# Recommendation top tower: embedding lookups, pairwise feature dots, three-layer MLP

A Trainium2 kernel in raw Bass, and a series of changes to it. Each change is traced through the code, then its result is given.

The kernel looks up 27 embedding features for four tiles of 128 batch rows: 20 tables by indirect DMA and 7 small tables by one-hot matmuls against three BF16 parts of the table. The tensor engine selects, transposes (`turn`), forms pairwise dot products (`gram`), transposes them into layer order and runs three MLP layers. The vector and scalar engines split the tables, build the one-hot operands, evacuate PSUM and apply the activations. Buffers such as `stage`, `part`, `hot` and `turn_ps` rotate through two or three slots. Every cross-engine order is a hand-written semaphore count: each `wait_ge` names how many increments must have arrived.

## The inputs

The reference program's inputs, by name, type and shape:

~~~text
dense_ctx: float32 [512, 16]
ids: int32 [512, 27]
tbl_0: float32 [1000, 128]
tbl_1: float32 [1250, 128]
tbl_2: float32 [125000, 128]
tbl_3: float32 [1250, 128]
tbl_4: float32 [1000, 128]
tbl_5: float32 [12500, 128]
tbl_6: float32 [1000, 128]
tbl_7: float32 [12500, 128]
tbl_8: float32 [1250, 128]
tbl_9: float32 [1250, 128]
tbl_10: float32 [1000, 128]
tbl_11: float32 [1250, 128]
tbl_12: float32 [1250, 128]
tbl_13: float32 [12500, 128]
tbl_14: float32 [1250, 128]
tbl_15: float32 [12500, 128]
tbl_16: float32 [12500, 128]
tbl_17: float32 [1250, 128]
tbl_18: float32 [12500, 128]
tbl_19: float32 [1250, 128]
tbl_20: float32 [12500, 128]
tbl_21: float32 [1250, 128]
tbl_22: float32 [1000, 128]
tbl_23: float32 [12500, 128]
tbl_24: float32 [1000, 128]
tbl_25: float32 [1250, 128]
tbl_26: float32 [1000, 128]
W_top1: float32 [367, 512]
b_top1: float32 [512]
W_top2: float32 [512, 256]
b_top2: float32 [256]
W_top3: float32 [256, 1]
~~~

## The kernel

This version passes the check below.

~~~python
from contextlib import ExitStack
import concourse.bass as bass
from concourse import mybir
F32 = mybir.dt.float32
F16 = mybir.dt.float16
BF16 = mybir.dt.bfloat16
I32 = mybir.dt.int32
U32 = mybir.dt.uint32
ALU = mybir.AluOpType
ACT = mybir.ActivationFunctionType
P = 128
NF = 27
SELECTED = [0, 4, 6, 10, 22, 24, 26]
GATHERED = [f for f in range(NF) if f not in SELECTED]
ORDER = GATHERED + SELECTED
NS = len(SELECTED)
NGA = len(GATHERED)
RP = 125
RP_EVEN = 112
QUADS = 4
QW = P // QUADS
GRP = 4
GROUPS = [(f, min(GRP, NGA - f)) for f in range(0, NGA, GRP)]
NG = len(GROUPS)
EARLY = 2 * NG
STEPS = 4
BLOCKS = [(u, min(STEPS * u + STEPS - 1, NF - 1)) for u in range((NF + STEPS - 1) // STEPS)]
NB = len(BLOCKS)
BASE = [sum(w for _, w in BLOCKS[:u]) for u in range(NB)]
PAIRS = sum(w for _, w in BLOCKS)
JH = QW // 2
PARTS = 3
def dlrm_tower(nc, dense_ctx, ids, tables, w1_steps, w2, b2, w3, out):
    B, ND = dense_ctx.shape
    TILES = B // P
    H1, H2 = w2.shape
    C1, C2 = H1 // P, H2 // P
    K1 = PAIRS + ND + 1
    CH = [tables[f].shape[0] // RP for f in SELECTED]
    CMAX = max(CH)
    with ExitStack() as ctx:
        def sb(name, shape, dt=F32):
            return ctx.enter_context(nc.sbuf_tensor(name, shape, dt))
        def ps(name, shape):
            return ctx.enter_context(nc.psum_tensor(name, shape, F32))
        def sem(name):
            return ctx.enter_context(nc.semaphore(name))
        idx = sb("idx", [P, TILES, NF], I32)
        ident = sb("ident", [P, P])
        ident16 = sb("ident16", [P, P], F16)
        row_no_int = {c: sb(f"row_no_int_{c}", [P, c], I32) for c in sorted(set(CH))}
        row_no = {c: sb(f"row_no_{c}", [P, c]) for c in row_no_int}
        wide_ids = sb("wide_ids", [P, 2, TILES, P], F16)
        stage = sb("stage", [P, 3, CMAX * P])
        part = sb("part", [P, 3, PARTS, CMAX * P], BF16)
        hot = sb("hot", [P, 2, CMAX, B], BF16)
        rows = sb("rows", [P, TILES, NGA, P])
        feats = sb("feats", [P, TILES, P * NF + QW - NF])
        dots = sb("dots", [P, NB * STEPS, QW])
        turned = sb("turned", [P, QUADS, K1])
        pairs = sb("pairs", [K1, STEPS, P])
        w1s = sb("w1s", [K1, STEPS, H1])
        w2s = sb("w2s", [P, C1, H2])
        w3s = sb("w3s", [P, C2])
        b2s = sb("b2s", [P, C2])
        h1 = sb("h1", [P, C1, P])
        h2 = sb("h2", [P, C2, P])
        y = sb("y", [1, B])
        turn_ps = ps("turn_ps", [P, 2, GRP, P])
        dots_ps = ps("dots_ps", [P, 2, 512])
        turned_ps = ps("turned_ps", [P, 2, STEPS, P])
        pairs_ps = ps("pairs_ps", [P, 2, STEPS, P])
        h1_ps = turned_ps
        h2_ps = pairs_ps
        y_ps = turned_ps[0:1, 0, 0, :]
        wide_ps = [turned_ps[:, k].rearrange("p a b -> p (a b)").bitcast(F16)[:, 0:B] for k in range(2)]
        select_ps = [pairs_ps[:, k].rearrange("p a b -> p (a b)") for k in range(2)]
        ids_in = sem("ids_in")
        ident_zero = sem("ident_zero")
        ident_done = sem("ident_done")
        ident16_done = sem("ident16_done")
        row_no_int_done = sem("row_no_int_done")
        row_no_done = sem("row_no_done")
        blank_done = sem("blank_done")
        ones_done = sem("ones_done")
        table_in = [sem(f"table_in_{k}") for k in range(3)]
        weights_in = sem("weights_in")
        dense_in = sem("dense_in")
        rows_in = [[sem(f"rows_in_{t}_{g}") for g in range(NG)] for t in range(TILES)]
        wide_done = sem("wide_done")
        spread_done = sem("spread_done")
        hot_done = sem("hot_done")
        high_done = sem("high_done")
        rest_done = sem("rest_done")
        mid_done = sem("mid_done")
        low_done = sem("low_done")
        select_done = sem("select_done")
        feats_sel = sem("feats_sel")
        turn_done = sem("turn_done")
        feats_dve = sem("feats_dve")
        feats_act = sem("feats_act")
        dots_done = sem("dots_done")
        dots_dve = sem("dots_dve")
        dots_act = sem("dots_act")
        turned_done = sem("turned_done")
        turned_dve = sem("turned_dve")
        turned_act = sem("turned_act")
        pairs_done = sem("pairs_done")
        pairs_dve = sem("pairs_dve")
        pairs_act = sem("pairs_act")
        h1_done = sem("h1_done")
        h1_dve = sem("h1_dve")
        h1_act = sem("h1_act")
        h2_done = sem("h2_done")
        h2_dve = sem("h2_dve")
        h2_act = sem("h2_act")
        y_done = sem("y_done")
        y_copied = sem("y_copied")
        out_done = sem("out_done")
        feats_fb = feats[:, :, 0:P * NF].rearrange("p t (b f) -> p f t b", f=NF)
        N_WEIGHTS = 4
        def lifter(n):
            if n < EARLY:
                return feats_act, n + 1
            late = n - EARLY
            return (feats_dve, late // 2 + 1) if late % 2 == 0 else (feats_act, EARLY + late // 2 + 1)
        def lift(eng, copy, n):
            t, (f, m) = n // NG, GROUPS[n % NG]
            eng.wait_ge(turn_done, n + 1)
            copy(feats_fb[:, f:f + m, t, :], turn_ps[:, n % 2, 0:m, :]).then_inc(lifter(n)[0], 1)
        def move_dots(eng, copy, done, t, h):
            eng.wait_ge(dots_done, 2 * t + h + 1)
            if t > 0:
                eng.wait_ge(turned_done, 2 * t)
            src = dots_ps[:, h, 0:JH * NF].rearrange("p (j m) -> p m j", m=NF)
            copy(dots[:, 0:NF, JH * h:JH * h + JH], src).then_inc(done, 1)
        def move_turned(eng, copy, done, t, h):
            eng.wait_ge(turned_done, 2 * t + h + 1)
            if t > 0:
                eng.wait_ge(pairs_done, 2 * t)
            for u, w in BLOCKS[STEPS * h:STEPS * h + STEPS]:
                src = turned_ps[:, h, u % STEPS, :].rearrange("p (q n) -> p q n", q=QUADS)
                last = copy(turned[:, :, BASE[u]:BASE[u] + w], src[:, :, 0:w])
            last.then_inc(done, 1)
        def move_pairs(eng, copy, done, t, h):
            eng.wait_ge(pairs_done, 2 * t + h + 1)
            if t > 0:
                eng.wait_ge(h1_done, 2 * t)
            src = pairs_ps[0:K1, h, 0:2, :].rearrange("k q (v j) -> k v q j", v=STEPS)
            dst = pairs[:, :, 2 * h * QW:(2 * h + 2) * QW].rearrange("k v (q j) -> k v q j", q=2)
            copy(dst, src).then_inc(done, 1)
        block = ctx.enter_context(nc.Block())
        @block.sync
        def _(sp):
            sp.dma_start(idx[:], ids.rearrange("(t p) f -> p t f", p=P)).then_inc(ids_in, 16)
            for k, f in enumerate(SELECTED):
                if k >= 3:
                    sp.wait_ge(low_done, k - 2)
                table = tables[f].rearrange("(p c) d -> p (c d)", p=RP)
                n = CH[k] * P
                for p0, p1 in ((0, RP_EVEN), (RP_EVEN, RP)):
                    sp.dma_start(stage[p0:p1, k % 3, 0:n], table[p0:p1, :]).then_inc(table_in[k % 3], 16)
            sp.dma_start(w1s[:], w1_steps).then_inc(weights_in, 16)
            sp.dma_start(w2s[:], w2.rearrange("(c p) h -> p c h", p=P)).then_inc(weights_in, 16)
            with nc.allow_non_contiguous_dma(reason="256 words each, once"):
                sp.dma_start(w3s[:], w3.rearrange("(c p) o -> p (c o)", p=P)).then_inc(weights_in, 16)
                sp.dma_start(b2s[:], b2.rearrange("(c p) -> p c", p=P)).then_inc(weights_in, 16)
            sp.wait_ge(ones_done, 1)
            dense = dense_ctx.rearrange("(t q j) e -> t j q e", q=QUADS, j=QW)
            for t in range(TILES):
                if t > 0:
                    sp.wait_ge(pairs_done, 2 * t)
                sp.dma_start(turned[0:QW, :, PAIRS:PAIRS + ND], dense[t]).then_inc(dense_in, 16)
            sp.wait_ge(y_copied, TILES)
            sp.dma_start(out.rearrange("b o -> o b"), y[:]).then_inc(out_done, 16)
            sp.wait_ge(out_done, 16)
        @block.gpsimd
        def _(pool):
            nc.gpsimd.memset(ident[:], 0.0).then_inc(ident_zero, 1)
            pool.wait_ge(ident_zero, 1)
            nc.gpsimd.affine_select(out=ident[:], in_=ident[:], compare_op=ALU.not_equal, fill=1.0, base=0,
                                    pattern=[[-1, P]], channel_multiplier=1).then_inc(ident_done, 1)
            for c in row_no:
                nc.gpsimd.iota(row_no_int[c][:], pattern=[[1, c]], base=0,
                               channel_multiplier=c).then_inc(row_no_int_done, 1)
            pool.wait_ge(ids_in, 16)
            for t in range(TILES):
                for g, (f0, n) in enumerate(GROUPS):
                    for i in range(f0, f0 + n):
                        f = GATHERED[i]
                        nc.gpsimd.indirect_dma_start(
                            rows[:, t, i, :], None, tables[f],
                            bass.IndirectOffsetOnAxis(ap=idx[:, t, f:f + 1].bitcast(U32), axis=0),
                        ).then_inc(rows_in[t][g], 16)
        @block.tensor
        def _(pe):
            def spread(k):
                pe.wait_ge(wide_done, k + 1)
                if k >= 2:
                    pe.wait_ge(hot_done, 2 * (k - 1))
                for t in range(TILES):
                    last = nc.tensor.transpose(wide_ps[k % 2][0:RP, t * P:(t + 1) * P], wide_ids[:, k % 2, t, 0:RP],
                                               ident16[:])
                last.then_inc(spread_done, 1)
            def select(k):
                if k >= 2:
                    pe.wait_ge(feats_sel, k - 1)
                for s in range(PARTS):
                    pe.wait_ge((high_done, mid_done, low_done)[s], k + 1)
                    for c in range(CH[k]):
                        if s == 0 and c == 0:
                            pe.wait_ge(hot_done, 2 * k + 1)
                        if s == 0 and c == CH[k] // 2:
                            pe.wait_ge(hot_done, 2 * k + 2)
                        last = nc.tensor.matmul(select_ps[k % 2], part[0:RP, k % 3, s, c * P:(c + 1) * P],
                                                hot[0:RP, k % 2, c, :], start=(s == 0 and c == 0),
                                                stop=(s == PARTS - 1 and c == CH[k] - 1))
                last.then_inc(select_done, 1)
            def turn(n):
                t, (f, m) = n // NG, GROUPS[n % NG]
                pe.wait_ge(rows_in[t][n % NG], 16 * m)
                if n >= 2:
                    pe.wait_ge(*lifter(n - 2))
                for i in range(m):
                    last = nc.tensor.transpose(turn_ps[:, n % 2, i, :], rows[:, t, f + i, :], ident[:])
                last.then_inc(turn_done, 1)
            def gram(t, h):
                pe.wait_ge(feats_sel, NS)
                pe.wait_ge(*lifter(NG * t + NG - 2))
                pe.wait_ge(*lifter(NG * t + NG - 1))
                if t > 0:
                    pe.wait_ge((dots_dve, dots_act)[h], t)
                for j in range(JH * h, JH * h + JH):
                    at = (j - JH * h) * NF
                    for q in range(QUADS):
                        b = (q * QW + j) * NF
                        last = nc.tensor.matmul(dots_ps[q * QW:(q + 1) * QW, h, at:at + NF],
                                                feats[:, t, b:b + QW], feats[:, t, b:b + NF], start=True, stop=True)
                last.then_inc(dots_done, 1)
            def turn_dots(t):
                pe.wait_ge(dots_dve, t + 1)
                pe.wait_ge(dots_act, t + 1)
                for h in range(2):
                    if t > 0:
                        pe.wait_ge((h1_dve, h1_act)[h], t)
                    for u, _ in BLOCKS[STEPS * h:STEPS * h + STEPS]:
                        src = dots[:, STEPS * u:STEPS * u + STEPS, :].rearrange("p v j -> p (v j)")
                        last = nc.tensor.transpose(turned_ps[:, h, u % STEPS, :], src, ident[:])
                    last.then_inc(turned_done, 1)
            def turn_pairs(t):
                pe.wait_ge(turned_dve, t + 1)
                pe.wait_ge(turned_act, t + 1)
                pe.wait_ge(dense_in, (t + 1) * 16)
                for h in range(2):
                    if t > 0:
                        pe.wait_ge((h2_dve, h2_act)[h], t)
                    for q in (2 * h, 2 * h + 1):
                        last = nc.tensor.transpose(pairs_ps[0:K1, h, q % 2, :], turned[:, q, :], ident[:])
                    last.then_inc(pairs_done, 1)
            def layer1(t):
                pe.wait_ge(pairs_dve, t + 1)
                pe.wait_ge(pairs_act, t + 1)
                if t > 0:
                    pe.wait_ge(y_copied, t)
                for c in range(C1):
                    for v in range(STEPS):
                        k = K1 if v == 0 else PAIRS
                        last = nc.tensor.matmul(h1_ps[:, c // (C1 // 2), c % (C1 // 2), :],
                                                w1s[0:k, v, c * P:(c + 1) * P], pairs[0:k, v, :],
                                                start=(v == 0), stop=(v == STEPS - 1))
                    if (c + 1) % (C1 // 2) == 0:
                        last.then_inc(h1_done, 1)
            def layer2(t):
                pe.wait_ge(h1_dve, t + 1)
                pe.wait_ge(h1_act, t + 1)
                for c in range(C2):
                    for k in range(C1):
                        last = nc.tensor.matmul(h2_ps[:, c, 0, :], w2s[:, k, c * P:(c + 1) * P], h1[:, k, :],
                                                start=(k == 0), stop=(k == C1 - 1))
                    last.then_inc(h2_done, 1)
            def layer3(t):
                pe.wait_ge(h2_dve, t + 1)
                pe.wait_ge(h2_act, t + 1)
                for k in range(C2):
                    last = nc.tensor.matmul(y_ps, w3s[:, k:k + 1], h2[:, k, :], start=(k == 0), stop=(k == C2 - 1))
                last.then_inc(y_done, 1)
            pe.wait_ge(ident16_done, 1)
            spread(0)
            pe.wait_ge(ident_done, 1)
            for k in range(NS):
                if k + 1 < NS:
                    spread(k + 1)
                select(k)
                for n in range(EARLY * k // NS, EARLY * (k + 1) // NS):
                    turn(n)
            pe.wait_ge(blank_done, 1)
            pe.wait_ge(ones_done, 1)
            pe.wait_ge(weights_in, 16 * N_WEIGHTS)
            gram(0, 0)
            gram(0, 1)
            turn_dots(0)
            gram(1, 0)
            turn_pairs(0)
            gram(1, 1)
            layer1(0)
            turn_dots(1)
            layer2(0)
            turn_pairs(1)
            layer3(0)
            layer1(1)
            for n in range(2 * NG, 3 * NG - 1):
                turn(n)
            layer2(1)
            turn(3 * NG - 1)
            layer3(1)
            gram(2, 0)
            gram(2, 1)
            turn_dots(2)
            turn(3 * NG)
            turn_pairs(2)
            turn(3 * NG + 1)
            layer1(2)
            turn(3 * NG + 2)
            layer2(2)
            turn(3 * NG + 3)
            layer3(2)
            turn(4 * NG - 1)
            gram(3, 0)
            gram(3, 1)
            turn_dots(3)
            turn_pairs(3)
            layer1(3)
            layer2(3)
            layer3(3)
        @block.vector
        def _(dve):
            copy = nc.vector.tensor_copy
            def rest(k):
                dve.wait_ge(high_done, k + 1)
                n = CH[k] * P
                nc.vector.tensor_tensor(stage[0:RP, k % 3, 0:n], stage[0:RP, k % 3, 0:n], part[0:RP, k % 3, 0, 0:n],
                                        ALU.subtract).then_inc(rest_done, 1)
            def low(k):
                dve.wait_ge(mid_done, k + 1)
                n = CH[k] * P
                nc.vector.tensor_tensor(part[0:RP, k % 3, 2, 0:n], stage[0:RP, k % 3, 0:n], part[0:RP, k % 3, 1, 0:n],
                                        ALU.subtract).then_inc(low_done, 1)
            def one_hot(k, h):
                if h == 0:
                    dve.wait_ge(spread_done, k + 1)
                    if k >= 2:
                        dve.wait_ge(select_done, k - 1)
                half = CH[k] // 2
                for c in range(h * half, h * half + half):
                    last = nc.vector.tensor_scalar(hot[0:RP, k % 2, c, :], wide_ps[k % 2][0:RP, :],
                                                   row_no[CH[k]][0:RP, c:c + 1], None, ALU.is_equal)
                last.then_inc(hot_done, 1)
            def relu1(t):
                dve.wait_ge(h1_done, 2 * t + 1)
                nc.vector.tensor_scalar_max(h1[:, 0:C1 // 2, :], h1_ps[:, 0, 0:C1 // 2, :], 0.0).then_inc(h1_dve, 1)
            def relu2(t):
                dve.wait_ge(h2_done, 2 * t + 1)
                nc.vector.tensor_scalar(h2[:, 0, :], h2_ps[:, 0, 0, :], b2s[:, 0:1], 0.0,
                                        ALU.add, ALU.max).then_inc(h2_dve, 1)
            def copy_y(t):
                dve.wait_ge(y_done, t + 1)
                copy(y[:, t * P:(t + 1) * P], y_ps).then_inc(y_copied, 1)
            nc.vector.memset(feats[:, :, P * NF:], 0.0)
            nc.vector.memset(dots[:, NF:, :], 0.0)
            nc.vector.memset(turned[:, :, PAIRS:], 0.0).then_inc(blank_done, 1)
            dve.wait_ge(ident_done, 1)
            copy(ident16[:], ident[:]).then_inc(ident16_done, 1)
            dve.wait_ge(blank_done, 1)
            nc.vector.memset(turned[0:QW, :, PAIRS + ND:], 1.0).then_inc(ones_done, 1)
            dve.wait_ge(row_no_int_done, len(row_no))
            for c in row_no:
                copy(row_no[c][:], row_no_int[c][:]).then_inc(row_no_done, 1)
            dve.wait_ge(row_no_done, len(row_no))
            for k in range(NS):
                if k == 0:
                    one_hot(0, 0)
                    rest(0)
                else:
                    rest(k)
                    one_hot(k, 0)
                low(k)
                one_hot(k, 1)
            move_dots(dve, copy, dots_dve, 0, 0)
            move_turned(dve, copy, turned_dve, 0, 0)
            move_dots(dve, copy, dots_dve, 1, 0)
            move_pairs(dve, copy, pairs_dve, 0, 0)
            relu1(0)
            move_turned(dve, copy, turned_dve, 1, 0)
            relu2(0)
            move_pairs(dve, copy, pairs_dve, 1, 0)
            copy_y(0)
            relu1(1)
            for n in range(2 * NG, 3 * NG - 1, 2):
                lift(dve, copy, n)
            relu2(1)
            lift(dve, copy, 3 * NG - 1)
            copy_y(1)
            move_dots(dve, copy, dots_dve, 2, 0)
            move_turned(dve, copy, turned_dve, 2, 0)
            move_pairs(dve, copy, pairs_dve, 2, 0)
            lift(dve, copy, 3 * NG + 1)
            relu1(2)
            relu2(2)
            lift(dve, copy, 3 * NG + 3)
            copy_y(2)
            move_dots(dve, copy, dots_dve, 3, 0)
            move_turned(dve, copy, turned_dve, 3, 0)
            move_pairs(dve, copy, pairs_dve, 3, 0)
            relu1(3)
            relu2(3)
            copy_y(3)
        @block.scalar
        def _(act):
            copy = nc.scalar.copy
            def widen(k):
                if k >= 2:
                    act.wait_ge(spread_done, k - 1)
                f = SELECTED[k]
                copy(wide_ids[:, k % 2, :, :], idx[:, :, f:f + 1].to_broadcast([P, TILES, P])).then_inc(wide_done, 1)
            def high(k):
                act.wait_ge(table_in[k % 3], 32 * (k // 3 + 1))
                if k >= 3:
                    act.wait_ge(select_done, k - 2)
                n = CH[k] * P
                copy(part[0:RP, k % 3, 0, 0:n], stage[0:RP, k % 3, 0:n]).then_inc(high_done, 1)
            def mid(k):
                act.wait_ge(rest_done, k + 1)
                n = CH[k] * P
                copy(part[0:RP, k % 3, 1, 0:n], stage[0:RP, k % 3, 0:n]).then_inc(mid_done, 1)
            def lift_selected(k):
                act.wait_ge(select_done, k + 1)
                copy(feats_fb[:, NGA + k, :, :], select_ps[k % 2].rearrange("p (t b) -> p t b", t=TILES)).then_inc(feats_sel, 1)
            def lift_round(k):
                lift_selected(k)
                for n in range(EARLY * k // NS, EARLY * (k + 1) // NS):
                    lift(act, copy, n)
            def relu1(t):
                act.wait_ge(h1_done, 2 * t + 2)
                nc.scalar.activation(h1[:, C1 // 2:, :], h1_ps[:, 1, 0:C1 // 2, :], ACT.Relu).then_inc(h1_act, 1)
            def relu2(t):
                act.wait_ge(h2_done, 2 * t + 2)
                nc.scalar.activation(h2[:, 1, :], h2_ps[:, 1, 0, :], ACT.Relu, bias=b2s[:, 1:2]).then_inc(h2_act, 1)
            act.wait_ge(ids_in, 16)
            widen(0)
            for k in range(NS):
                if k + 1 < NS:
                    widen(k + 1)
                high(k)
                mid(k)
                if k >= 2:
                    lift_round(k - 2)
            lift_round(NS - 2)
            lift_round(NS - 1)
            move_dots(act, copy, dots_act, 0, 1)
            move_turned(act, copy, turned_act, 0, 1)
            move_pairs(act, copy, pairs_act, 0, 1)
            move_dots(act, copy, dots_act, 1, 1)
            act.wait_ge(weights_in, 16 * N_WEIGHTS)
            relu1(0)
            move_turned(act, copy, turned_act, 1, 1)
            relu2(0)
            move_pairs(act, copy, pairs_act, 1, 1)
            relu1(1)
            for n in range(2 * NG + 1, 3 * NG - 1, 2):
                lift(act, copy, n)
            relu2(1)
            move_dots(act, copy, dots_act, 2, 1)
            move_turned(act, copy, turned_act, 2, 1)
            lift(act, copy, 3 * NG)
            move_pairs(act, copy, pairs_act, 2, 1)
            relu1(2)
            lift(act, copy, 3 * NG + 2)
            relu2(2)
            lift(act, copy, 4 * NG - 1)
            move_dots(act, copy, dots_act, 3, 1)
            move_turned(act, copy, turned_act, 3, 1)
            move_pairs(act, copy, pairs_act, 3, 1)
            relu1(3)
            relu2(3)
def first_layer_rows(nd):
    at = []
    for v in range(STEPS):
        for u, w in BLOCKS:
            m = STEPS * u + v
            for n in range(min(m, w) if m < NF else 0):
                lo, hi = sorted((ORDER[n], ORDER[m]))
                at.append((BASE[u] + n, v, hi * (hi - 1) // 2 + lo))
    return at + [(PAIRS + e, 0, NF * (NF - 1) // 2 + e) for e in range(nd)]
def kernel(**inputs):
    import numpy as np
    import concourse.bacc as bacc
    from concourse.bass_utils import run_bass_kernel_spmd
    nc = bacc.Bacc("TRN2", target_bir_lowering=False, num_devices=1)
    arrays, dram = {}, {}
    def give(name, a):
        a = np.ascontiguousarray(a)
        arrays[f"in_{name}_dram"] = a
        dram[name] = nc.dram_tensor(f"in_{name}_dram", a.shape, mybir.dt.from_np(a.dtype), kind="ExternalInput").ap()
    for name, a in inputs.items():
        if name not in ("W_top1", "b_top1"):
            give(name, a)
    w1 = np.asarray(inputs["W_top1"])
    nd = inputs["dense_ctx"].shape[1]
    steps = np.zeros((PAIRS + nd + 1, STEPS, w1.shape[1]), w1.dtype)
    part, step, row = np.array(first_layer_rows(nd)).T
    steps[part, step] = w1[row]
    steps[-1, 0] = inputs["b_top1"]
    give("w1_steps", steps)
    batch = inputs["ids"].shape[0]
    out = nc.dram_tensor("out_0_dram", (batch, 1), F32, kind="ExternalOutput").ap()
    dlrm_tower(nc, dram["dense_ctx"], dram["ids"], [dram[f"tbl_{f}"] for f in range(NF)], dram["w1_steps"],
               dram["W_top2"], dram["b_top2"], dram["W_top3"], out)
    r = run_bass_kernel_spmd(nc, [arrays], core_ids=[0])
    return r.results[0]["out_0_dram"]
~~~

## The check

Each version is built for the chip and then run in the instruction-level simulator with its race detector on. The run must end, and the outputs must be finite and agree with the reference within bounds. A version can fail by a data race (a PSUM bank conflict among them), a semaphore race, a deadlock, NaN or inf, wrong values, a read of memory that it has not written, or a refusal by the build. The simulator fills memory that was never written with NaN and refuses most reads of bytes that still belong to an earlier tile.

## Change 1, to the kernel above

~~~diff
--- before.py
+++ after.py
@@ -52,10 +52,10 @@
         row_no = {c: sb(f"row_no_{c}", [P, c]) for c in row_no_int}
         wide_ids = sb("wide_ids", [P, 2, TILES, P], F16)
         stage = sb("stage", [P, 3, CMAX * P])
-        part = sb("part", [P, 3, PARTS, CMAX * P], BF16)
+        part = sb("part", [P, 2, PARTS, CMAX * P], BF16)
         hot = sb("hot", [P, 2, CMAX, B], BF16)
         rows = sb("rows", [P, TILES, NGA, P])
-        feats = sb("feats", [P, TILES, P * NF + QW - NF])
+        feats = sb("feats", [P, B * NF + QW - NF])
         dots = sb("dots", [P, NB * STEPS, QW])
         turned = sb("turned", [P, QUADS, K1])
         pairs = sb("pairs", [K1, STEPS, P])
@@ -117,7 +117,7 @@
         y_done = sem("y_done")
         y_copied = sem("y_copied")
         out_done = sem("out_done")
-        feats_fb = feats[:, :, 0:P * NF].rearrange("p t (b f) -> p f t b", f=NF)
+        feats_fb = feats[:, 0:B * NF].rearrange("p (b f) -> p f b", f=NF)
         N_WEIGHTS = 4
         def lifter(n):
             if n < EARLY:
@@ -127,7 +127,7 @@
         def lift(eng, copy, n):
             t, (f, m) = n // NG, GROUPS[n % NG]
             eng.wait_ge(turn_done, n + 1)
-            copy(feats_fb[:, f:f + m, t, :], turn_ps[:, n % 2, 0:m, :]).then_inc(lifter(n)[0], 1)
+            copy(feats_fb[:, f:f + m, t * P:(t + 1) * P], turn_ps[:, n % 2, 0:m, :]).then_inc(lifter(n)[0], 1)
         def move_dots(eng, copy, done, t, h):
             eng.wait_ge(dots_done, 2 * t + h + 1)
             if t > 0:
@@ -212,7 +212,7 @@
                             pe.wait_ge(hot_done, 2 * k + 1)
                         if s == 0 and c == CH[k] // 2:
                             pe.wait_ge(hot_done, 2 * k + 2)
-                        last = nc.tensor.matmul(select_ps[k % 2], part[0:RP, k % 3, s, c * P:(c + 1) * P],
+                        last = nc.tensor.matmul(select_ps[k % 2], part[0:RP, k % 2, s, c * P:(c + 1) * P],
                                                 hot[0:RP, k % 2, c, :], start=(s == 0 and c == 0),
                                                 stop=(s == PARTS - 1 and c == CH[k] - 1))
                 last.then_inc(select_done, 1)
@@ -233,9 +233,9 @@
                 for j in range(JH * h, JH * h + JH):
                     at = (j - JH * h) * NF
                     for q in range(QUADS):
-                        b = (q * QW + j) * NF
+                        b = (t * P + q * QW + j) * NF
                         last = nc.tensor.matmul(dots_ps[q * QW:(q + 1) * QW, h, at:at + NF],
-                                                feats[:, t, b:b + QW], feats[:, t, b:b + NF], start=True, stop=True)
+                                                feats[:, b:b + QW], feats[:, b:b + NF], start=True, stop=True)
                 last.then_inc(dots_done, 1)
             def turn_dots(t):
                 pe.wait_ge(dots_dve, t + 1)
@@ -338,12 +338,12 @@
             def rest(k):
                 dve.wait_ge(high_done, k + 1)
                 n = CH[k] * P
-                nc.vector.tensor_tensor(stage[0:RP, k % 3, 0:n], stage[0:RP, k % 3, 0:n], part[0:RP, k % 3, 0, 0:n],
+                nc.vector.tensor_tensor(stage[0:RP, k % 3, 0:n], stage[0:RP, k % 3, 0:n], part[0:RP, k % 2, 0, 0:n],
                                         ALU.subtract).then_inc(rest_done, 1)
             def low(k):
                 dve.wait_ge(mid_done, k + 1)
                 n = CH[k] * P
-                nc.vector.tensor_tensor(part[0:RP, k % 3, 2, 0:n], stage[0:RP, k % 3, 0:n], part[0:RP, k % 3, 1, 0:n],
+                nc.vector.tensor_tensor(part[0:RP, k % 2, 2, 0:n], stage[0:RP, k % 3, 0:n], part[0:RP, k % 2, 1, 0:n],
                                         ALU.subtract).then_inc(low_done, 1)
             def one_hot(k, h):
                 if h == 0:
@@ -365,7 +365,7 @@
             def copy_y(t):
                 dve.wait_ge(y_done, t + 1)
                 copy(y[:, t * P:(t + 1) * P], y_ps).then_inc(y_copied, 1)
-            nc.vector.memset(feats[:, :, P * NF:], 0.0)
+            nc.vector.memset(feats[:, B * NF:], 0.0)
             nc.vector.memset(dots[:, NF:, :], 0.0)
             nc.vector.memset(turned[:, :, PAIRS:], 0.0).then_inc(blank_done, 1)
             dve.wait_ge(ident_done, 1)
@@ -424,21 +424,17 @@
                 copy(wide_ids[:, k % 2, :, :], idx[:, :, f:f + 1].to_broadcast([P, TILES, P])).then_inc(wide_done, 1)
             def high(k):
                 act.wait_ge(table_in[k % 3], 32 * (k // 3 + 1))
-                if k >= 3:
-                    act.wait_ge(select_done, k - 2)
+                if k >= 2:
+                    act.wait_ge(select_done, k - 1)
                 n = CH[k] * P
-                copy(part[0:RP, k % 3, 0, 0:n], stage[0:RP, k % 3, 0:n]).then_inc(high_done, 1)
+                copy(part[0:RP, k % 2, 0, 0:n], stage[0:RP, k % 3, 0:n]).then_inc(high_done, 1)
             def mid(k):
                 act.wait_ge(rest_done, k + 1)
                 n = CH[k] * P
-                copy(part[0:RP, k % 3, 1, 0:n], stage[0:RP, k % 3, 0:n]).then_inc(mid_done, 1)
+                copy(part[0:RP, k % 2, 1, 0:n], stage[0:RP, k % 3, 0:n]).then_inc(mid_done, 1)
             def lift_selected(k):
                 act.wait_ge(select_done, k + 1)
-                copy(feats_fb[:, NGA + k, :, :], select_ps[k % 2].rearrange("p (t b) -> p t b", t=TILES)).then_inc(feats_sel, 1)
-            def lift_round(k):
-                lift_selected(k)
-                for n in range(EARLY * k // NS, EARLY * (k + 1) // NS):
-                    lift(act, copy, n)
+                copy(feats_fb[:, NGA + k, :], select_ps[k % 2]).then_inc(feats_sel, 1)
             def relu1(t):
                 act.wait_ge(h1_done, 2 * t + 2)
                 nc.scalar.activation(h1[:, C1 // 2:, :], h1_ps[:, 1, 0:C1 // 2, :], ACT.Relu).then_inc(h1_act, 1)
@@ -452,10 +448,13 @@
                     widen(k + 1)
                 high(k)
                 mid(k)
-                if k >= 2:
-                    lift_round(k - 2)
-            lift_round(NS - 2)
-            lift_round(NS - 1)
+                if k > 0:
+                    lift_selected(k - 1)
+                    for n in range(EARLY * (k - 1) // NS, EARLY * k // NS):
+                        lift(act, copy, n)
+            lift_selected(NS - 1)
+            for n in range(EARLY * (NS - 1) // NS, EARLY):
+                lift(act, copy, n)
             move_dots(act, copy, dots_act, 0, 1)
             move_turned(act, copy, turned_act, 0, 1)
             move_pairs(act, copy, pairs_act, 0, 1)
~~~

The change cuts `part` to two slots, stores the `feats` tiles back to back with one shared pad, and lifts each selected table one round earlier. Two things are to be checked: whether `high`'s wait on `select_done` covers every reader of the slot it overwrites, and whether every word of the `QW`-wide `feats` slice that `gram` reads is written and ordered before that read.

From k = 2 on, `high(k)` waits for `select_done` at k - 1, which is the increment on the last matmul of `select(k - 2)`, the previous user of slot `k % 2`. That select waits on `low_done`, and `low` waits on `mid_done`, which waits on `rest_done`. Every reader of the slot is covered.

With tiles back to back, batch row r starts at word 27r, and a 32-word slice takes five words of row r + 1. `gram(0, 1)` reaches into row 128, written by lifts 5 and 6; turn(9), issued earlier, already waited for `feats_act` at 8. `gram(1, 1)` at j = 31, q = 3 has b = 255 * 27 = 6885 and reads up to word 6916. Words 6912 to 6916 are features 0 to 4 of row 256, written by lifts 10 and 11.

Those lifts wait for turns 10 and 11, which the tensor engine issues after `layer1(1)`, behind `gram(1, 1)`. The memset clears only the words after row 511. `move_turned` drops the resulting rows through `src[:, :, 0:w]`, but `gram` has read five words of `feats` that nothing had yet written.

Verdict: it reads memory that it has not written, or goes out of bounds.

Result: the version read memory that it had not written, or went out of bounds.

~~~text
RuntimeError: Attempt to read data for sbuf tensor feats (id: 16) accessed memory that's partially uninitialized
~~~

## Change 2, to the kernel above

~~~diff
--- before.py
+++ after.py
@@ -291,13 +291,14 @@
                 if k + 1 < NS:
                     spread(k + 1)
                 select(k)
-                for n in range(EARLY * k // NS, EARLY * (k + 1) // NS):
+                for n in range((EARLY - 1) * k // NS, (EARLY - 1) * (k + 1) // NS):
                     turn(n)
             pe.wait_ge(blank_done, 1)
             pe.wait_ge(ones_done, 1)
             pe.wait_ge(weights_in, 16 * N_WEIGHTS)
             gram(0, 0)
             gram(0, 1)
+            turn(EARLY - 1)
             turn_dots(0)
             gram(1, 0)
             turn_pairs(0)
@@ -383,8 +384,8 @@
                 else:
                     rest(k)
                     one_hot(k, 0)
-                low(k)
-                one_hot(k, 1)
+                    low(k)
+                    one_hot(k, 1)
             move_dots(dve, copy, dots_dve, 0, 0)
             move_turned(dve, copy, turned_dve, 0, 0)
             move_dots(dve, copy, dots_dve, 1, 0)
@@ -394,12 +395,12 @@
             relu2(0)
             move_pairs(dve, copy, pairs_dve, 1, 0)
             copy_y(0)
+            lift(dve, copy, 2 * NG)
             relu1(1)
-            for n in range(2 * NG, 3 * NG - 1, 2):
-                lift(dve, copy, n)
             relu2(1)
+            lift(dve, copy, 2 * NG + 2)
+            copy_y(1)
             lift(dve, copy, 3 * NG - 1)
-            copy_y(1)
             move_dots(dve, copy, dots_dve, 2, 0)
             move_turned(dve, copy, turned_dve, 2, 0)
             move_pairs(dve, copy, pairs_dve, 2, 0)
@@ -437,7 +438,7 @@
                 copy(feats_fb[:, NGA + k, :, :], select_ps[k % 2].rearrange("p (t b) -> p t b", t=TILES)).then_inc(feats_sel, 1)
             def lift_round(k):
                 lift_selected(k)
-                for n in range(EARLY * k // NS, EARLY * (k + 1) // NS):
+                for n in range((EARLY - 1) * k // NS, (EARLY - 1) * (k + 1) // NS):
                     lift(act, copy, n)
             def relu1(t):
                 act.wait_ge(h1_done, 2 * t + 2)
@@ -457,6 +458,7 @@
             lift_round(NS - 2)
             lift_round(NS - 1)
             move_dots(act, copy, dots_act, 0, 1)
+            lift(act, copy, EARLY - 1)
             move_turned(act, copy, turned_act, 0, 1)
             move_pairs(act, copy, pairs_act, 0, 1)
             move_dots(act, copy, dots_act, 1, 1)
@@ -466,9 +468,9 @@
             relu2(0)
             move_pairs(act, copy, pairs_act, 1, 1)
             relu1(1)
-            for n in range(2 * NG + 1, 3 * NG - 1, 2):
-                lift(act, copy, n)
+            lift(act, copy, 2 * NG + 1)
             relu2(1)
+            lift(act, copy, 2 * NG + 3)
             move_dots(act, copy, dots_act, 2, 1)
             move_turned(act, copy, turned_act, 2, 1)
             lift(act, copy, 3 * NG)
~~~

The change defers the last early `turn` and `lift` past the first `gram` calls, reorders tile 2's lifts, and indents `low(k)` and `one_hot(k, 1)` under the `else`. Two things are to be checked: whether the lift order on both engines can advance against the tensor engine's `turn`, `layer2` and `layer3`, and whether `low_done` and `hot_done` reach every count `select` awaits, with their data written.

The rounds now hold turns and lifts 0 to 8. Turn(9) needs lift(7), from `lift_round(6)`, and lift(9) follows a `move_dots` that needs only `gram(0, 1)`, ahead of turn(9). In tile 2 the tensor engine runs turns 10 to 13, `layer2(1)`, turn(14), `layer3(1)`. Turns 12 and 13 need lifts 10 and 11, both ahead of `relu2(1)`; turn(14) needs lift(12), which follows `relu2(1)` and so needs `layer2(1)` and turn(12), both issued ahead of turn(14). This order advances.

Under the `else`, table 0 gets only `one_hot(0, 0)` and `rest(0)`. `select(0)` waits for `hot_done` at 2 before chunk `CH[k] // 2`. The second increment comes from `one_hot(1, 0)`, which needs `spread(1)`, issued ahead of `select(0)`, and which fills slot 1. The wait passes, and the matmul reads the second half of `hot` slot 0. The next writer of that slot, `one_hot(2, 0)`, waits for `select(0)`, so the bytes were not yet written.

A second fault lies later: `low_done` gets 6 increments and `hot_done` 13, while `select(6)` awaits 7 and 14. `select(0)` meets the unwritten half first.

Verdict: it reads memory that it has not written, or goes out of bounds.

Result: the version read memory that it had not written, or went out of bounds.

~~~text
RuntimeError: Attempt to read data for sbuf tensor hot (id: 14) accessed memory that's uninitialized
~~~

## Change 3, to the kernel above

~~~diff
--- before.py
+++ after.py
@@ -271,13 +271,14 @@
                     if (c + 1) % (C1 // 2) == 0:
                         last.then_inc(h1_done, 1)
             def layer2(t):
-                pe.wait_ge(h1_dve, t + 1)
-                pe.wait_ge(h1_act, t + 1)
-                for c in range(C2):
-                    for k in range(C1):
-                        last = nc.tensor.matmul(h2_ps[:, c, 0, :], w2s[:, k, c * P:(c + 1) * P], h1[:, k, :],
-                                                start=(k == 0), stop=(k == C1 - 1))
-                    last.then_inc(h2_done, 1)
+                for half in range(2):
+                    pe.wait_ge((h1_dve, h1_act)[half], t + 1)
+                    for c in range(C2):
+                        for k in range(half * C1 // 2, (half + 1) * C1 // 2):
+                            last = nc.tensor.matmul(h2_ps[:, c, 0, :], w2s[:, k, c * P:(c + 1) * P], h1[:, k, :],
+                                                    start=(k == 0), stop=(k == C1 - 1))
+                        if half == 1:
+                            last.then_inc(h2_done, 1)
             def layer3(t):
                 pe.wait_ge(h2_dve, t + 1)
                 pe.wait_ge(h2_act, t + 1)
@@ -291,13 +292,14 @@
                 if k + 1 < NS:
                     spread(k + 1)
                 select(k)
-                for n in range(EARLY * k // NS, EARLY * (k + 1) // NS):
+                for n in range((EARLY - 1) * k // NS, (EARLY - 1) * (k + 1) // NS):
                     turn(n)
             pe.wait_ge(blank_done, 1)
             pe.wait_ge(ones_done, 1)
             pe.wait_ge(weights_in, 16 * N_WEIGHTS)
             gram(0, 0)
             gram(0, 1)
+            turn(EARLY - 1)
             turn_dots(0)
             gram(1, 0)
             turn_pairs(0)
@@ -307,12 +309,14 @@
             layer2(0)
             turn_pairs(1)
             layer3(0)
+            turn(2 * NG)
             layer1(1)
-            for n in range(2 * NG, 3 * NG - 1):
-                turn(n)
+            turn(2 * NG + 1)
             layer2(1)
+            turn(2 * NG + 2)
+            layer3(1)
+            turn(2 * NG + 3)
             turn(3 * NG - 1)
-            layer3(1)
             gram(2, 0)
             gram(2, 1)
             turn_dots(2)
@@ -379,12 +383,14 @@
             for k in range(NS):
                 if k == 0:
                     one_hot(0, 0)
+                    one_hot(0, 1)
                     rest(0)
+                    low(0)
                 else:
                     rest(k)
                     one_hot(k, 0)
-                low(k)
-                one_hot(k, 1)
+                    low(k)
+                    one_hot(k, 1)
             move_dots(dve, copy, dots_dve, 0, 0)
             move_turned(dve, copy, turned_dve, 0, 0)
             move_dots(dve, copy, dots_dve, 1, 0)
@@ -437,7 +443,7 @@
                 copy(feats_fb[:, NGA + k, :, :], select_ps[k % 2].rearrange("p (t b) -> p t b", t=TILES)).then_inc(feats_sel, 1)
             def lift_round(k):
                 lift_selected(k)
-                for n in range(EARLY * k // NS, EARLY * (k + 1) // NS):
+                for n in range((EARLY - 1) * k // NS, (EARLY - 1) * (k + 1) // NS):
                     lift(act, copy, n)
             def relu1(t):
                 act.wait_ge(h1_done, 2 * t + 2)
@@ -457,6 +463,7 @@
             lift_round(NS - 2)
             lift_round(NS - 1)
             move_dots(act, copy, dots_act, 0, 1)
+            lift(act, copy, EARLY - 1)
             move_turned(act, copy, turned_act, 0, 1)
             move_pairs(act, copy, pairs_act, 0, 1)
             move_dots(act, copy, dots_act, 1, 1)
@@ -466,9 +473,9 @@
             relu2(0)
             move_pairs(act, copy, pairs_act, 1, 1)
             relu1(1)
-            for n in range(2 * NG + 1, 3 * NG - 1, 2):
-                lift(act, copy, n)
+            lift(act, copy, 2 * NG + 1)
             relu2(1)
+            lift(act, copy, 2 * NG + 3)
             move_dots(act, copy, dots_act, 2, 1)
             move_turned(act, copy, turned_act, 2, 1)
             lift(act, copy, 3 * NG)
~~~

The change splits `layer2` into two halves over `h1`, spreads tile 2's turns between the layers, defers one early turn, and reorders the vector engine's first round. Two things are to be checked: whether the interleaved `h2_ps` groups accumulate intact with each half's `h1` ready, and whether the new `turn` order can advance against the order of `lift`, `relu2` and `copy_y`.

`h2_ps[:, c, 0, :]` moves 4 * 128 fp32 words, 2 KiB, per c, so the two groups sit in different banks. Half 0 may now start before `h1_act` rises; `h2_ps` is `pairs_ps`, and `layer1(t)` has already waited for both of its `move_pairs(t)` readers. The Trainium skill's page "PSUM — Partial Sum Buffer" says a starting matmul clears written-bits only in its own bank. Each group starts at k = 0, in half 0, and half 1 adds. Half 0 reads the `h1` chunks counted by `h1_dve`, half 1 those counted by `h1_act`. `h2_done` rises only in half 1, for bank 0 and then bank 1, matching the two `relu2` waits.

The tensor order is turn(10), `layer1(1)`, turn(11), `layer2(1)`, turn(12), `layer3(1)`, turns 13 and 14. The vector engine runs `relu1(1)`, lifts 10 and 12, `relu2(1)`, lift(14), `copy_y(1)`. Turn(12) needs lift(10); lift(12) needs turn(12), which precedes `layer3(1)`, so `relu2(1)` follows in time. The scalar engine runs lift(11), `relu2(1)`, lift(13). Turns 13 and 14 need lifts 11 and 12.

Deferred turn(9) needs lift(7), and lift(9) sits behind a `move_dots` gated by the earlier `gram(0, 1)`. In the first round `one_hot(0, 1)` needs only `spread(0)`, and `low(0)` follows `rest(0)`. Every wait is met.

Verdict: it passes the check.

Result: the version passed the check.

## Change 4, to the kernel above

~~~diff
--- before.py
+++ after.py
@@ -212,7 +212,7 @@
                             pe.wait_ge(hot_done, 2 * k + 1)
                         if s == 0 and c == CH[k] // 2:
                             pe.wait_ge(hot_done, 2 * k + 2)
-                        last = nc.tensor.matmul(select_ps[k % 2], part[0:RP, k % 3, s, c * P:(c + 1) * P],
+                        last = nc.tensor.matmul(select_ps[k % 2], part[0:RP, k % 2, s, c * P:(c + 1) * P],
                                                 hot[0:RP, k % 2, c, :], start=(s == 0 and c == 0),
                                                 stop=(s == PARTS - 1 and c == CH[k] - 1))
                 last.then_inc(select_done, 1)
@@ -338,12 +338,12 @@
             def rest(k):
                 dve.wait_ge(high_done, k + 1)
                 n = CH[k] * P
-                nc.vector.tensor_tensor(stage[0:RP, k % 3, 0:n], stage[0:RP, k % 3, 0:n], part[0:RP, k % 3, 0, 0:n],
+                nc.vector.tensor_tensor(stage[0:RP, k % 3, 0:n], stage[0:RP, k % 3, 0:n], part[0:RP, k % 2, 0, 0:n],
                                         ALU.subtract).then_inc(rest_done, 1)
             def low(k):
                 dve.wait_ge(mid_done, k + 1)
                 n = CH[k] * P
-                nc.vector.tensor_tensor(part[0:RP, k % 3, 2, 0:n], stage[0:RP, k % 3, 0:n], part[0:RP, k % 3, 1, 0:n],
+                nc.vector.tensor_tensor(part[0:RP, k % 2, 2, 0:n], stage[0:RP, k % 3, 0:n], part[0:RP, k % 2, 1, 0:n],
                                         ALU.subtract).then_inc(low_done, 1)
             def one_hot(k, h):
                 if h == 0:
@@ -424,21 +424,17 @@
                 copy(wide_ids[:, k % 2, :, :], idx[:, :, f:f + 1].to_broadcast([P, TILES, P])).then_inc(wide_done, 1)
             def high(k):
                 act.wait_ge(table_in[k % 3], 32 * (k // 3 + 1))
-                if k >= 3:
-                    act.wait_ge(select_done, k - 2)
+                if k >= 2:
+                    act.wait_ge(select_done, k - 1)
                 n = CH[k] * P
-                copy(part[0:RP, k % 3, 0, 0:n], stage[0:RP, k % 3, 0:n]).then_inc(high_done, 1)
+                copy(part[0:RP, k % 2, 0, 0:n], stage[0:RP, k % 3, 0:n]).then_inc(high_done, 1)
             def mid(k):
                 act.wait_ge(rest_done, k + 1)
                 n = CH[k] * P
-                copy(part[0:RP, k % 3, 1, 0:n], stage[0:RP, k % 3, 0:n]).then_inc(mid_done, 1)
+                copy(part[0:RP, k % 2, 1, 0:n], stage[0:RP, k % 3, 0:n]).then_inc(mid_done, 1)
             def lift_selected(k):
                 act.wait_ge(select_done, k + 1)
                 copy(feats_fb[:, NGA + k, :, :], select_ps[k % 2].rearrange("p (t b) -> p t b", t=TILES)).then_inc(feats_sel, 1)
-            def lift_round(k):
-                lift_selected(k)
-                for n in range(EARLY * k // NS, EARLY * (k + 1) // NS):
-                    lift(act, copy, n)
             def relu1(t):
                 act.wait_ge(h1_done, 2 * t + 2)
                 nc.scalar.activation(h1[:, C1 // 2:, :], h1_ps[:, 1, 0:C1 // 2, :], ACT.Relu).then_inc(h1_act, 1)
@@ -452,10 +448,13 @@
                     widen(k + 1)
                 high(k)
                 mid(k)
-                if k >= 2:
-                    lift_round(k - 2)
-            lift_round(NS - 2)
-            lift_round(NS - 1)
+                if k > 0:
+                    lift_selected(k - 1)
+                    for n in range(EARLY * (k - 1) // NS, EARLY * k // NS):
+                        lift(act, copy, n)
+            lift_selected(NS - 1)
+            for n in range(EARLY * (NS - 1) // NS, EARLY):
+                lift(act, copy, n)
             move_dots(act, copy, dots_act, 0, 1)
             move_turned(act, copy, turned_act, 0, 1)
             move_pairs(act, copy, pairs_act, 0, 1)
~~~

The change uses only two of `part`'s three slots, tightens `high`'s wait on `select_done`, and lifts each selected table and its early groups one round earlier. Two things are to be checked: whether `select(k - 2)` has finished with a `part` slot before `high(k)` overwrites it, and whether the scalar engine's new order can advance against `select`, `turn` and `one_hot`.

All five users of `part`, namely `high`, `mid`, `rest`, `low` and `select`, index `k % 2`. From k = 2, `high(k)` waits for `select_done` at k - 1, the increment of `select(k - 2)`. That select waited for `low_done`, behind `mid_done` and `rest_done`, so no reader of the slot remains. `mid(k)` and `low(k)` write only after `rest_done` and `mid_done`, which follow `high(k)`.

Scalar iteration k runs `widen(k + 1)`, `high(k)`, `mid(k)`, `lift_selected(k - 1)` and the lifts of round k - 1. The rounds are {0}, {1}, {2, 3}, {4}, {5, 6}, {7}, {8, 9}. From n = 2, turn(n) waits for lift(n - 2), which lies in an earlier round: turn(3) of round 2 needs lift(1) of round 1. So round k - 1 needs lifts from iteration k - 1 or before.

`select(k - 1)` needs `one_hot(k - 1, 1)` and `low(k - 1)`, which rest on `spread(k - 1)`, `mid(k - 1)` and `select(k - 3)`. `spread(k)` ahead of it needs `widen(k)`, from iteration k - 1. `high(k)` repeats a count that `lift_selected(k - 2)` already awaited. All waits point backwards.

Verdict: it passes the check.

Result: the version passed the check.

## Change 5, on top of change 3

~~~diff
--- before.py
+++ after.py
@@ -292,7 +292,7 @@
                 if k + 1 < NS:
                     spread(k + 1)
                 select(k)
-                for n in range((EARLY - 1) * k // NS, (EARLY - 1) * (k + 1) // NS):
+                for n in range(EARLY * k // NS, EARLY * (k + 1) // NS):
                     turn(n)
             pe.wait_ge(blank_done, 1)
             pe.wait_ge(ones_done, 1)
@@ -383,14 +383,12 @@
             for k in range(NS):
                 if k == 0:
                     one_hot(0, 0)
-                    one_hot(0, 1)
                     rest(0)
-                    low(0)
                 else:
                     rest(k)
                     one_hot(k, 0)
-                    low(k)
-                    one_hot(k, 1)
+                low(k)
+                one_hot(k, 1)
             move_dots(dve, copy, dots_dve, 0, 0)
             move_turned(dve, copy, turned_dve, 0, 0)
             move_dots(dve, copy, dots_dve, 1, 0)
@@ -400,12 +398,12 @@
             relu2(0)
             move_pairs(dve, copy, pairs_dve, 1, 0)
             copy_y(0)
+            lift(dve, copy, 2 * NG)
             relu1(1)
-            for n in range(2 * NG, 3 * NG - 1, 2):
-                lift(dve, copy, n)
             relu2(1)
+            lift(dve, copy, 2 * NG + 2)
+            copy_y(1)
             lift(dve, copy, 3 * NG - 1)
-            copy_y(1)
             move_dots(dve, copy, dots_dve, 2, 0)
             move_turned(dve, copy, turned_dve, 2, 0)
             move_pairs(dve, copy, pairs_dve, 2, 0)
@@ -443,7 +441,7 @@
                 copy(feats_fb[:, NGA + k, :, :], select_ps[k % 2].rearrange("p (t b) -> p t b", t=TILES)).then_inc(feats_sel, 1)
             def lift_round(k):
                 lift_selected(k)
-                for n in range((EARLY - 1) * k // NS, (EARLY - 1) * (k + 1) // NS):
+                for n in range(EARLY * k // NS, EARLY * (k + 1) // NS):
                     lift(act, copy, n)
             def relu1(t):
                 act.wait_ge(h1_done, 2 * t + 2)
@@ -463,7 +461,6 @@
             lift_round(NS - 2)
             lift_round(NS - 1)
             move_dots(act, copy, dots_act, 0, 1)
-            lift(act, copy, EARLY - 1)
             move_turned(act, copy, turned_act, 0, 1)
             move_pairs(act, copy, pairs_act, 0, 1)
             move_dots(act, copy, dots_act, 1, 1)
@@ -473,9 +470,9 @@
             relu2(0)
             move_pairs(act, copy, pairs_act, 1, 1)
             relu1(1)
-            lift(act, copy, 2 * NG + 1)
+            for n in range(2 * NG + 1, 3 * NG - 1, 2):
+                lift(act, copy, n)
             relu2(1)
-            lift(act, copy, 2 * NG + 3)
             move_dots(act, copy, dots_act, 2, 1)
             move_turned(act, copy, turned_act, 2, 1)
             lift(act, copy, 3 * NG)
~~~

The change returns the early turns and lifts to full `EARLY` rounds, restores the first vector round, and reorders tile 2's lifts on the vector and scalar engines. Two things are to be checked: whether `turn_done` at `n + 1` means that `turn(n)` has filled the slot `lift(n)` reads, and whether the scalar order of `lift(2 * NG + 3)` and `relu2(1)` fits the tensor engine's `turn` and `layer3(1)`.

The version it starts from has `turn(EARLY - 1)` after `gram(0, 1)`, and the diff leaves that call in. The round loop now issues turns 0 to 9 too, so turn(9) runs twice and `turn_done` is 11 before turn(10). From then on a count of n + 1 comes from turn(n - 1).

The second turn(9) writes `turn_ps[:, 1]`, waiting only for its rows and `feats_act` at 8, which is lift(7). Lift(9), the tenth `feats_act` increment, reads that bank once the first turn(9) is done. Between the two calls the tensor engine waits for three setup semaphores, `feats_sel` at 7 and `feats_act` at 4 and 5. `lift_selected(6)`, the seventh, precedes lifts 8 and 9. Nothing orders lift(9)'s read before the write, and the Trainium skill's page "PSUM — Partial Sum Buffer" makes overlapping accesses to one bank and quadrant a collision.

On the scalar engine lift(13) now precedes `relu2(1)`, which `layer3(1)`, ahead of turn(13), needs. Only the surplus increment passes its wait for 14, at turn(12), before turn(13) fills the bank: a second fault, reached later.

Verdict: it fails with a data race.

Result: the version failed with a data race.

~~~text
PsumBankConflict: PSUM bank conflict (core 0): PE WRITE(turn_ps) and the earlier Activation READ(turn_ps) both use PSUM bank 1, partitions 0-31, and nothing orders them: the earlier instruction is Activation instruction #38 and engine PE is only synchronized with Activation instructions through #36. Two engines may not access one 2048-byte PSUM bank within the same 32-partition quadrant at the same time, reads included and whether or not their bytes overlap (here partitions 0-127 on Activation and 0-127 on PE): the bank is one single-ported RAM per partition and the hardware does not arbitrate. On trn2 the NEFF runs to completion and NRT reports TRAINIUM_NC_ERROR_TYPE_PSUM_COLLISION (NRT_EXEC_COMPLETED_WITH_ERR, code 1004), a colliding read can return corrupted data and a colliding Activation or DVE write is mostly dropped; measured for every pairing of a PE write, an Activation read or write and a DVE read or write in one block, clean across quadrants and across banks. Order the two with a semaphore wait, or put them on different banks. (neuron-cc's scheduler fences such pairs, in a pass concourse does not run; Tile serializes the accesses to each PSUM bank.)
[cut]
~~~
